# A change to a kernel

A Trainium2 kernel in raw Bass. Each change is traced through the code before it is run; then its result is given, and at the end why.

## The inputs

From the reference program:

~~~python
kernel_name = 'mk_xattn_ffn_d4_seqx_r8_a8e6a6'
~~~

The reference program's inputs, by name, type and shape:

~~~text
x: float32 [4, 512, 128]
ctx_1024: float32 [4, 77, 128]
mask_1xSxS2_ff0: float32 [1, 512, 77]
mask_BxSxS2_bk0: bool [4, 512, 77]
L0_xattn_fm_w: float32 [8, 8]
L0_xattn_fm_b: float32 [8]
L0_xattn_fc_w: float32 [128, 256]
L0_xattn_fc_b: float32 [128]
L0_ffn_Wg: float32 [128, 8]
L0_ffn_Ws1: float32 [128, 256]
L0_ffn_Ws3: float32 [128, 256]
L0_ffn_Ws2: float32 [256, 128]
L0_ffn_We1: float32 [8, 128, 256]
L0_ffn_We3: float32 [8, 128, 256]
L0_ffn_We2: float32 [8, 256, 128]
L1_xattn_Wq: float32 [128, 128]
L1_xattn_bq: float32 [128]
L1_xattn_Wk: float32 [128, 128]
L1_xattn_bk: float32 [128]
L1_xattn_Wv: float32 [128, 128]
L1_xattn_bv: float32 [128]
L1_xattn_Wo: float32 [128, 128]
L1_xattn_bo: float32 [128]
L1_ffn_gate_w: float32 [8, 128]
L1_ffn_gate_b: float32 [8]
L1_ffn_w1: float32 [8, 128, 512]
L1_ffn_b1: float32 [8, 512]
L1_ffn_w2: float32 [8, 512, 128]
L1_ffn_b2: float32 [8, 128]
L2_xattn_kernel_q: float32 [1, 1, 128, 128]
L2_xattn_kernel_k: float32 [1, 1, 128, 128]
L2_xattn_kernel_v: float32 [1, 1, 128, 128]
L2_xattn_bias_q: float32 [128]
L2_xattn_bias_k: float32 [128]
L2_xattn_bias_v: float32 [128]
L2_ffn_W1: float32 [512, 128]
L2_ffn_b1: float32 [512]
L2_ffn_W2: float32 [128, 512]
L2_ffn_b2: float32 [128]
L2_ffn_scale: float32 []
L3_xattn_Wq: float32 [128, 128]
L3_xattn_Wkv: float32 [128, 256]
L3_xattn_Wproj: float32 [128, 128]
L3_xattn_bproj: float32 [128]
L3_ffn_ln1_g: float32 [128]
L3_ffn_ln1_b: float32 [128]
L3_ffn_ln2_g: float32 [128]
L3_ffn_ln2_b: float32 [128]
L3_ffn_wq: float32 [128, 128]
L3_ffn_bq: float32 [128]
L3_ffn_wk: float32 [128, 128]
L3_ffn_bk: float32 [128]
L3_ffn_wv: float32 [128, 128]
L3_ffn_bv: float32 [128]
L3_ffn_wo: float32 [128, 128]
L3_ffn_bo: float32 [128]
L3_ffn_gate_w: float32 [128, 8]
L3_ffn_gate_b: float32 [8]
L3_ffn_w1: float32 [8, 128, 512]
L3_ffn_b1: float32 [8, 512]
L3_ffn_w2: float32 [8, 512, 128]
L3_ffn_b2: float32 [8, 128]
~~~

## The kernel

This version passes the check below. Parts that the changes do not touch are left out, as marked.

~~~python
from contextlib import ExitStack
from itertools import islice
import numpy as np
import concourse.bass as bass
from concourse import mybir
F32 = mybir.dt.float32
F32R = mybir.dt.float32r
BF16 = mybir.dt.bfloat16
U8 = mybir.dt.uint8
I32 = mybir.dt.int32
ALU = mybir.AluOpType
ACT = mybir.ActivationFunctionType
# ... lines 13 to 15 left out
CK = NB * NKP
EPS = 1e-5
BIG = 1e30
# ... lines 19 to 24 stand in the diff
        self.sem, self.by, self.n, self.total, self.place = sem, by, 0, 0, {}
    def __call__(self, *key):
# ... lines 27 to 31 left out
    def at(self, *key):
        return self.sem, self.place[key] if Signal.sure else 0
    def all(self):
        return self.sem, self.total
    def again(self):
        self.n, self.total = 0, self.n
class Waits:
    def __init__(self, e):
        self.e, self.met = e, {}
    def wait_ge(self, sem, value):
        if value and self.met.get(sem.name, 0) < value:
            self.met[sem.name] = value
            self.e.wait_ge(sem, value)
class Blank:
# ... lines 46 to 50 left out
    def value_load(self, *a, **k):
        return 0
class Banks:
# ... lines 54 to 64 left out
    def take_at(self, k, signal, *key):
        free = self.ends.get(k)
        self.ends[k] = (signal, key)
        self.place[signal, key] = k
        return free[0].at(*free[1]) if free else (None, 0)
    def take(self, signal, *key):
        alone = [k for k in self.order if k ^ 1 not in self.order] if self.paired else []
        k = (alone or self.order)[0]
        self.order.remove(k)
        self.order.append(k)
        return k, self.take_at(k, signal, *key)
# ... lines 76 to 80 left out
    def of(self, signal, *key):
        return self.place.get((signal, key), 0)
def weave(*streams):
    def time(k):
        s, n = streams[k], at[k]
        if isinstance(s[1], list):
            return s[1][min(n, len(s[1]) - 1)]
        return n / s[1] + (s[2] if len(s) > 2 else 0)
    at, live = [0] * len(streams), set(range(len(streams)))
    while live:
        k = min(live, key=lambda i: (time(i), i))
        try:
            next(streams[k][0])
            at[k] += 1
        except StopIteration:
            live.remove(k)
def by_turns(*streams):
    live = list(streams)
    while live:
        for s in list(live):
            try:
                next(s)
                yield
            except StopIteration:
                live.remove(s)
def idle(n):
    for _ in range(n):
        yield
def none():
    return iter(())
def program(nc, A, out):
    with ExitStack() as ctx:
        def sb(name, cols, dt=F32):
            return ctx.enter_context(nc.sbuf_tensor(name, [128, cols], dt))
        signals = []
        def signal(name, by=1):
            signals.append(Signal(ctx.enter_context(nc.semaphore(name)), by))
            return signals[-1]
        def mm(e, o, l, r, first=True, last=True):
            return e.matmul(o, l, r, start=first, stop=last, skip_group_check=True)
        PS = ctx.enter_context(nc.psum_tensor("PS", [128, 8, 512], F32))
        X = sb("X", NB * 512)
        Xb = [X[:, 512 * b:512 * b + 512] for b in range(NB)]
        RA = sb("RA", 8192)
        with nc.sbuf_tensor("CX", [128, 10240], F32) as CXt:
            CX = CXt
# ... lines 127 to 130 left out
        RB = sb("RB", 8192)
# ... lines 132 to 141 left out
        OT = sb("OT", 2048)
# ... lines 143 to 169 left out
        ints3 = sb("ints3", 48, I32)
        d3 = [nc.dram_tensor(f"d3{g}", (128 * NT, 128), F32, kind="Internal").ap() for g in range(2)]
        o3 = [nc.dram_tensor(f"o3{g}", (128 * NT, 128), F32, kind="Internal").ap() for g in range(2)]
        d0 = [nc.dram_tensor(f"d0{g}", (128 * NT0, 128), F32, kind="Internal").ap() for g in range(2)]
        o0 = [nc.dram_tensor(f"o0{g}", (128 * NT0, 128), F32, kind="Internal").ap() for g in range(2)]
# ... lines 175 to 225 left out
        xts0 = [RB[:, 3072 + 512 * n:3584 + 512 * n] for n in range(2)]
        G0 = [[RB[:, 4096 + 1024 * b + 512 * n:4608 + 1024 * b + 512 * n] for n in range(2)] for b in range(NB)]
        hid0 = [OT[:, 256 * n:256 * n + 256] for n in range(3)]
        hidT0 = [OT[:, 768 + 256 * n:1024 + 256 * n] for n in range(3)]
        res0 = [CX[:, 1024 + 512 * n:1536 + 512 * n] for n in range(2)]
# ... lines 231 to 233 left out
        C0 = S0[:, 0:128 + 8 * NT0]
        T1 = S0[:, 512:1024]
        raws1 = [OT[:, 0:512], OT[:, 512:1024]]
        outs1 = [OT[:, 1024:1536], OT[:, 1536:2048]]
# ... lines 238 to 244 stand in the diff
            return ap.rearrange("p (t e) -> p t e", t=4)
# ... lines 246 to 260 left out
        a1 = Att(8, r8, one(w1v[:, 0:128]), one(w1v[:, 128:256]), w1v[:, 256:384], one(w1v[:, 384:512]),
# ... lines 262 to 292 left out
        q0x = [signal("f00", 16), signal("f01", 16)]
        q0o = [[signal(f"o0{g}{i}", 16) for i in range(2)] for g in range(2)]
# ... lines 295 to 297 left out
        scored, weighed, finT, finN, outp = signal("scored"), signal("weighed"), signal("finT"), signal("finN"), signal("outp")
        kproj, vproj, logit, up0, down0 = signal("kproj"), signal("vproj"), signal("logit"), signal("up0"), signal("down0")
        capT, capU, capD, pe2 = signal("capT"), signal("capU"), signal("capD"), signal("pe2")
        e3, e0 = signal("e3"), signal("e0")
# ... lines 302 to 304 left out
        mts, ots, a0e = signal("mts"), signal("ots"), signal("a0e")
# ... lines 306 to 308 left out
        route_, glu, mixed, capV, dve2, d3e, masks, gath = (signal("route"), signal("glu"), signal("mixed"), signal("capV"), signal("dve2"),
                                                             signal("d3e"), signal("masks"), signal("gath"))
        d0e, comb = signal("d0e"), signal("comb")
        pinit, rstd, xrow = signal("pinit"), signal("rstd"), signal("xrow")
        banks = Banks(range(8))
# ... lines 314 to 349 left out
        before = {2: 0, 3: 1, 8: 2, 9: 3, 10: 8, 11: 9, 20: 10, 21: 11, 22: 20, 23: 21}
        def mx_free(key):
            return mxT.at(before[key[0]]) if key[0] in before else init.at("mxc")
        def rt_free(key):
            if key[0] == "r":
                return route_.at("p0", 1, "slot", 2 + key[1]) if key[1] < 2 else route_.at("r", key[1] - 2, "w")
# ... lines 356 to 358 left out
            if i < 8:
                return route_.at("p0", 0, "slot", i - 6) if i >= 6 else (None, 0)
            return route_.at("r", i - 18, "w") if i < 22 else onorm.at(i - 2, 3)
        def ot_free(key):
            if key[0] == "s":
# ... lines 364 to 370 stand in the diff
                return outp.at(*(("s", key[1] - 1) if key[1] else (23,)))
            i = key[0]
            return vprep.at("l0", 3) if i == 0 else capU.at(7, 3) if i == 20 else outp.at(3 if i == 8 else i - 1)
        def tensor(e, w):
# ... lines 375 to 387 left out
            def norm(i):
                return none()
            def prepare(a):
# ... lines 391 to 422 left out
            def ahead(i):
                kind, b = units[i]
                a = att[kind]
                w.wait_ge(*banks.take_at(1, hT, i))
# ... lines 427 to 532 left out
            def tail(i):
                kind, b = units[i]
                if kind in att:
                    values(i, 3)
                    yield
                    yield from finish(att[kind], (i,), True)
            def gate(b):
# ... lines 540 to 556 left out
                R = rt[:, 512 * (i % 2):512 * (i % 2) + 448]
# ... lines 558 to 563 left out
            def shared(b):
# ... lines 565 to 584 left out
            def place0(g):
                k, free = banks.take(route_, "p0", g, 1)
                w.wait_ge(*free)
                w.wait_ge(*route_.at(5 + 2 * g, "sums"))
                mm(e, PS[:, k, 0:8], ones[:, :], P0[g][:, 64:72]).then_inc(*e0("count", g))
                banks.hold(k)
# ... lines 591 to 640 stand in the diff
                w.wait_ge(*free)
                w.wait_ge(*normed.at("r", b))
# ... lines 643 to 658 left out
                R = rt[:, 512 * (b % 2):512 * (b % 2) + 512]
# ... lines 660 to 662 left out
            def capacity():
# ... lines 664 to 672 left out
                def up(x):
# ... lines 674 to 679 left out
                def down(x):
# ... lines 681 to 713 left out
            def l2x_back(i):
# ... lines 715 to 725 left out
                P = slot[aslots.of(pe2, i, "o")]
# ... lines 727 to 855 left out
            def route3(b):
# ... lines 857 to 877 left out
                R = rt[:, 512 * (b % 2):512 * (b % 2) + 512]
# ... lines 879 to 969 left out
            def hook(name, places=()):
                if name == "banks":
                    banks.only(places)
                elif name == "self":
                    banks.only(range(4), True)
                elif name == "experts3":
                    banks.only(range(8))
# ... lines 977 to 980 left out
        def scalar(e, w):
# ... lines 982 to 987 left out
            def norm(i):
                return none()
            def prepare(a):
                for c in range(a.nq):
                    yield
                    P = PS[:, banks.of(kact, a.n0, c), 0:CK].rearrange("p (b k) -> p b k", b=4)
# ... lines 994 to 1035 left out
            def ahead(i):
# ... lines 1037 to 1042 left out
                for c in range(a.nq):
                    P = PS[:, 1 - c, :]
# ... lines 1045 to 1067 left out
            def back(i):
# ... lines 1069 to 1077 left out
                elif kind == "l2f":
                    for c in range(4):
                        s, free = aslots.take(pe2, i, "down", c)
                        w.wait_ge(*free)
                        w.wait_ge(*pe2.at(i, "up", c))
                        e.activation(slot[s], PS[:, banks.of(act2, i, "up", c), :], ACT.Gelu, bias=cols[:, 13 + c:14 + c],
                                     scale=1.0).then_inc(*act2(i, "up", c))
# ... lines 1085 to 1099 left out
            def finish(a, key):
                nc2 = NH * a.vd // 128
                yield from idle(4)
                for c in range(nc2):
                    w.wait_ge(*finN.at(*key, c))
                    w.wait_ge(*oc_free(key))
                    e.activation(OC[:, 512 * c:512 * c + 512], PS[:, banks.of(oc, *key, c), :], ACT.Copy).then_inc(*oc(*key, c))
                    yield
                yield
            def tail(i):
                kind, b = units[i]
                if kind in att:
                    yield
                    yield from finish(att[kind], (i,))
            def gate(b):
                i = 4 + b
                yield from turn(i)
                yield from idle(14)
                gv = rt[:, 512 * (i % 2) + 384:512 * (i % 2) + 392]
                w.wait_ge(*route_.at(i, 15))
                e.activation(gv, gv, ACT.Exp, bias=0.0, scale=-1.0).then_inc(*aroute(i))
                yield
                yield
            def shared(b):
                i = 4 + b
                for c in range(2):
                    s, free = aslots.take(down0, i, c)
                    w.wait_ge(*free)
                    w.wait_ge(*up0.at(i, c, 0))
                    e.activation(slot[s], PS[:, banks.of(silu, i, c), :], ACT.Silu).then_inc(*silu(i, c))
# ... lines 1130 to 1166 stand in the diff
                w.wait_ge(*turned.at("r", b))
                e.activation(T1, PS[:, banks.of(aroute, b, "T"), :], ACT.Copy).then_inc(*aroute(b, "T"))
                yield from idle(9)
                E = rt[:, 512 * (b % 2) + 352:512 * (b % 2) + 384]
                w.wait_ge(*route_.at("r", b, 7))
                e.activation(E, E, ACT.Exp).then_inc(*aroute(b, "e"))
                yield from idle(6)
            def capacity():
                def up(x):
                    for c in range(4):
                        if c % 2 == 0:
                            P = slot[(4 * x + c) % 8]
# ... lines 1179 to 1197 left out
            def self_norms(b):
# ... lines 1199 to 1205 left out
                for n, (N, bias_) in enumerate(((QN[b % 2], a4.bq), (KNv[b % 2], a4.bk))):
                    w.wait_ge(*projected.at("n", b, n))
                    if b == 1:
                        w.wait_ge(*finT.at(23, 3))
# ... lines 1210 to 1214 left out
            def first(s):
                w.wait_ge(*projected.at("s", s))
                w.wait_ge(*qs_free(s))
                e.activation(QS[s % 3], PS[:, banks.of(qact, "s", s), :], ACT.Copy).then_inc(*qact("s", s))
# ... lines 1219 to 1261 left out
            def experts3(g):
# ... lines 1263 to 1269 left out
                def up(i):
# ... lines 1271 to 1275 left out
                def middle(i):
# ... lines 1277 to 1286 left out
                def down(i):
# ... lines 1288 to 1300 left out
        def vector(e, w):
# ... lines 1302 to 1324 left out
            def norm(i):
# ... lines 1326 to 1399 left out
            def ahead(i):
                yield from idle(att[units[i][0]].nq + 1)
# ... lines 1402 to 1417 left out
                    e.tensor_scalar(m4, m4.bitcast(F32), 0.0, None, ALU.max).then_inc(*rmax(i, "all"))
# ... lines 1419 to 1459 left out
            def finish(a, key, par, dst, row, x1=None):
                vd, nc2 = a.vd, NH * a.vd // 128
                for j in range(4):
                    O = PS[:, banks.of(onorm, *key, j), :].rearrange("p (h c) -> p h c", c=32)
                    R = den[:, 64 * par + 16 * j:64 * par + 16 * j + 16]
# ... lines 1465 to 1485 left out
            def tail(i):
                kind, b = units[i]
                if kind not in att:
                    return
                values(i, 3)
                yield
                X1 = rt[:, 512 * (i % 2):512 * (i % 2) + 64].rearrange("p (t h) -> p t h", t=4) if kind == "l3x" else None
                yield from finish(att[kind], (i,), i % 2, Xb[b], xrow.at(i), X1)
# ... lines 1494 to 1512 left out
            def gate(b):
# ... lines 1514 to 1516 left out
                R = rt[:, 512 * (i % 2):512 * (i % 2) + 448]
# ... lines 1518 to 1551 left out
                e.tensor_scalar(T[:, 0:4], T[:, 0:4], 3.0, None, ALU.mult).then_inc(*route_(i, 19))
# ... lines 1553 to 1555 left out
                e.tensor_tensor(w0[b].rearrange("p (a t) -> p a t", a=2), gv.rearrange("p (a t) -> p a t", a=2),
                                T[:, 4:8].rearrange("p (o t) -> p o t", o=1).broadcast_to((128, 2, 4)), ALU.mult).then_inc(*route_(i, "w"))
                yield
            def shared(b):
                i = 4 + b
                for c in range(2):
                    P = slot[aslots.of(down0, i, c)]
                    w.wait_ge(*silu.at(i, c))
                    w.wait_ge(*up0.at(i, c, 1))
                    e.tensor_tensor(P, P, PS[:, banks.of(glu, i, c), :], ALU.mult).then_inc(*glu(i, c))
                    yield
                yield
                w.wait_ge(*down0.at(i))
                e.scalar_tensor_tensor(Xb[b], PS[:, banks.of(mixed, i), :], 1.0 / 3.0, Xb[b], ALU.mult, ALU.add).then_inc(*mixed(i))
            def place0(g):
# ... lines 1571 to 1573 left out
                T, te = M0[:, 88:88 + 8 * NT0], M0[:, 272:272 + NT0]
                wide = lambda ap: ap.rearrange("p (o e) -> p o e", o=1).broadcast_to((128, 8, 8))
                yield
                w.wait_ge(*e0.at("count", g))
                w.wait_ge(*ld["c0"].all())
                w.wait_ge(*(route_.at("p0", 0, "te") if g else (None, 0)))
                e.tensor_tensor(v8(cmp_), PS[:, banks.of(route_, "p0", g, 1), 0:8].rearrange("p (e o) -> p e o", o=1).broadcast_to((128, 8, 8)),
                                v8(c_k), ALU.is_gt).then_inc(*route_(*key, 1))
# ... lines 1582 to 1584 left out
                e.tensor_tensor(v8(cmp_), wide(nt), v8(c_low), ALU.mult).then_inc(*route_(*key, 3))
# ... lines 1586 to 1588 left out
                e.tensor_scalar(b128, base, 128.0, -1.0, ALU.mult, ALU.add).then_inc(*route_(*key, 5))
                yield
                for b in (2 * g, 2 * g + 1):
                    R = rt[:, 512 * (b % 2):512 * (b % 2) + 448]
                    C, P = R[:, 32:64], R[:, 312:376].rearrange("p (a x) -> p a x", a=2)
# ... lines 1594 to 1598 left out
                    e.tensor_tensor(P, picks, C.rearrange("p (o x) -> p o x", o=1).broadcast_to((128, 2, 32)), ALU.mult).then_inc(*route_(*key, 7, b))
# ... lines 1600 to 1604 left out
                e.tensor_tensor(v8(T), base.rearrange("p (o e) -> p o e", o=1).broadcast_to((128, NT0, 8)), v8(c_tile), ALU.is_le).then_inc(*route_(*key, 9))
                w.wait_ge(*route_.at(*key, 9))
                e.tensor_reduce(te, v8(T), AX, ALU.add).then_inc(*route_(*key, 10))
                w.wait_ge(*route_.at(*key, 10))
                e.tensor_scalar(te, te, -1.0, None, ALU.add).then_inc(*route_(*key, 11))
# ... lines 1610 to 1642 stand in the diff
                for n in range(2):
                    if n:
                        w.wait_ge(*comb.at("one", b))
                    for t in range(4):
                        x = Xb[b][:, 128 * t:128 * t + 128]
                        m = e.scalar_tensor_tensor(x, G0[b][n][:, 128 * t:128 * t + 128], w0[b][:, 4 * n + t:4 * n + t + 1], x, ALU.mult, ALU.add)
                    m.then_inc(*(comb(b) if n else comb("one", b)))
                yield
            def route(b):
# ... lines 1652 to 1660 left out
                R = rt[:, 512 * (b % 2):512 * (b % 2) + 448]
# ... lines 1662 to 1695 left out
                e.tensor_scalar(C2, psl2, CAP + 0.5, 10000.0, ALU.is_gt, ALU.mult).then_inc(*route_(*key, 10))
# ... lines 1697 to 1699 left out
                e.tensor_tensor(C, C, oh1, ALU.mult).then_inc(*route_(*key, 12))
# ... lines 1701 to 1715 left out
            def capacity():
# ... lines 1717 to 1721 left out
                def up(x):
# ... lines 1723 to 1730 left out
                def down(x):
# ... lines 1732 to 1795 left out
            def route3(b):
                key = ("r3", b)
                R = rt[:, 512 * (b % 2):512 * (b % 2) + 448]
# ... lines 1799 to 1822 left out
            def place3(g):
# ... lines 1824 to 1845 left out
                for b in (2 * g, 2 * g + 1):
                    R = rt[:, 512 * (b % 2):512 * (b % 2) + 448]
# ... lines 1848 to 1867 left out
                e.tensor_copy(ints3[:, 16 * g:16 * g + NT], te).then_inc(*route_(*key, "te"))
# ... lines 1869 to 1879 left out
            def experts3(g):
                def turn3(q):
                    yield
                def up(i):
# ... lines 1884 to 1888 left out
                def middle(i):
# ... lines 1890 to 1899 left out
                def down(i):
# ... lines 1901 to 1916 left out
            def hook(name, *a):
# ... lines 1918 to 1956 left out
        def gpsimd(e, w):
# ... lines 1958 to 1979 left out
            def norm(i):
                kind, b = units[i]
                if kind == "l2x":
                    yield
                yield from layernorm(i % 2, (i,))
                if kind in rows:
                    add_row(Xb[b], rows[kind], (i,))
                if kind == "l2x" and b < 2:
                    gather(b + 2)
            def route(b):
                yield from layernorm(2, ("r", b))
                yield from idle(14)
                H = slot[8 + b % 2]
                w.wait_ge(*route_.at("r", b, "slot"))
                w.wait_ge(*normed.at("r", b))
                w.wait_ge(*ld["zero"].all())
                for t in range(4):
                    e.indirect_dma_start(dbuf, bass.IndirectOffsetOnAxis(ap=ints[:, 4 * b + t:4 * b + t + 1], axis=0),
                                         H[:, 128 * t:128 * t + 128], None, bounds_check=8 * CAP - 1, oob_is_err=False).then_inc(*sc1[b](t))
                yield
# ... lines 2000 to 2024 left out
            def gather3(b):
# ... lines 2026 to 2028 left out
                for t in range(4):
                    e.indirect_dma_start(G3[b][:, 128 * t:128 * t + 128], None, o3[b // 2],
                                         bass.IndirectOffsetOnAxis(ap=ints3[:, 32 + 4 * b + t:33 + 4 * b + t], axis=0),
# ... lines 2032 to 2038 stand in the diff
                    w.wait_ge(*normed.at(4 + b))
                    for t in range(4):
                        for n in range(2):
# ... lines 2042 to 2049 stand in the diff
                for t in range(4):
                    for n in range(2):
                        c = 8 * b + 4 * n + t
# ... lines 2053 to 2059 stand in the diff
                    gather(0)
                    gather(1)
                elif name == "l3x1":
                    w.wait_ge(*ld["l3sel"].all())
                    e.tensor_copy(RR[:, 6144:8192], RB[:, 6144:8192]).then_inc(*pinit("sel"))
# ... lines 2065 to 2070 left out
        def sync(e, w):
# ... lines 2072 to 2091 left out
            def capacity():
                def fetch(x):
                    for q in sc1:
                        w.wait_ge(*q.all())
                    w.wait_ge(*(capT.at(x - 2) if x >= 2 else finT.at(11, 3)))
                    o = raws1[x % 2]
                    e.dma_start(o[:, 0:256].rearrange("p (t d) -> p t d", t=2),
                                dbuf[CAP * x:CAP * x + 256, :].rearrange("(t p) d -> p t d", p=128)).then_inc(*ex[x % 2](x))
                    e.dma_start(o[0:64, 256:384], dbuf[CAP * x + 256:CAP * x + CAP, :]).then_inc(*ex[x % 2](x))
                def down(x):
# ... lines 2102 to 2118 left out
            def experts3(g):
                def fetch(q):
                    n, a = quads[q][1], quads[q][0]
                    w.wait_ge(*q3in[2 * g].all())
                    w.wait_ge(*q3in[2 * g + 1].all())
                    j = 4 * g + q - 2
                    w.wait_ge(*(e3.at("x", j // 4, j % 4) if j >= 0 else weighed.at("s", 11, 3)))
                    e.dma_start(raws3[q % 2][:, 0:128 * n].rearrange("p (t d) -> p t d", t=n),
                                d3[g][a:a + 128 * n, :].rearrange("(t p) d -> p t d", p=128)).then_inc(*q3x[q % 2](g, q))
                def turn3(q):
                    yield
                    if q + 1 < len(quads):
                        fetch(q + 1)
                def down(i):
# ... lines 2133 to 2137 left out
                        e.dma_start(o3[g][a:a + 128 * n, :].rearrange("(t p) d -> p t d", p=128),
                                    slot[6 + q % 2][:, 0:128 * n].rearrange("p (t d) -> p t d", t=n)).then_inc(*q3o[g][q](q))
# ... lines 2140 to 2169 stand in the diff
                w.wait_ge(*resid.at("out", b))
                e.dma_start(out[b].rearrange("(t p) d -> p t d", p=128), Xb[b].rearrange("p (t d) -> p t d", t=4)).then_inc(*fin(b))
                yield
            def hook(name, *a):
                if name == "l0f0":
                    w.wait_ge(*vproj.at("l0", 3))
                    load("l2w", S2[:, :], A["l2_w"])
# ... lines 2177 to 2183 stand in the diff
                    for b in range(NB):
                        w.wait_ge(*comb.at(b))
# ... lines 2186 to 2199 left out
                elif name == "l3x1":
                    w.wait_ge(*dve2.at(19, "w2"))
                    load("c3", C3[:, 0:368], A["c_3"])
                    w.wait_ge(*pe2.at(19, "down"))
# ... lines 2204 to 2238 left out
            order(nothing, nothing, front, nothing, nothing, nothing, nothing, capacity, nothing, nothing, nothing, nothing, maxima, nothing, nothing,
                  nothing, nothing, nothing, experts3, gather3, nothing, nothing, nothing, experts0, nothing, hook)
            w.wait_ge(*fin.all())
        def p3_free(g, step, i):
            if g == 0 and i < 3:
                return weighed.at("s", 15, 3)
            return e3.at(step, *((g, i - 3) if i >= 3 else (g - 1, NT - 3 + i)))
        def x3_free(g, q):
            j = 4 * g + q - 2
            return e3.at("u", j // 4, 4 * (j % 4) + quads[j % 4][1] - 1) if j >= 0 else weighed.at("s", 11, 3)
# ... lines 2249 to 2273 stand in the diff
                    yield from up(i)
                if i % 4 == 1 and i // 4 + 1 < len(quads):
                    yield from turn3(i // 4 + 1)
                if 0 <= i - 1 < NT:
                    yield from middle(i - 1)
                if 0 <= i - 2:
                    yield from down(i - 2)
        def order(norm, ahead, front, back, tail, prepare, route, capacity, l2_prepare, self_norms, first, second, maxima, third, fourth, tail4,
                  route3, place3, experts3, gather3, gate, shared, place0, experts0, gather0, hook):
            FRONT = {"l2x": 3, "l2f": 6}
            BACK = {"l2x": 3, "l2f": 5}
            RING = {8: [4, 5, 6], 9: [1], 12: range(8), 20: [4, 5, 6, 7], 21: [1]}
            def cross(i):
                return 0 <= i < 24 and units[i][0] in att
            def run(i, *more):
                if i in RING:
                    hook("banks", RING[i])
                first = i in (0, 8, 12, 20)
                streams = []
                if cross(i) and first:
                    streams.append((ahead(i), [0.0, 0.01, 0.02]))
                if i < 24:
                    streams.append((front(i), [0.03, 0.25, 0.5, 0.75, 0.95] if cross(i) else FRONT[units[i][0]]))
                if cross(i - 1) and i != 12:
                    streams.append((back(i - 1), [0.06, 0.31, 0.38, 0.56, 0.63, 0.81, 0.88]))
                elif i not in (0, 8, 12):
                    n = BACK[units[i - 1][0]]
                    streams.append((back(i - 1), 2 * n, 0.05) if i == 20 else (back(i - 1), n, 0.2))
                if cross(i - 2) and i not in (12, 13):
                    streams.append((tail(i - 2), [0.12] + [0.15 + 0.05 * n if i >= 10 and i <= 12 else 0.4 + 0.07 * n for n in range(8)]))
                if i < 23 and i != 11:
                    streams.append((norm(i + 1), [0.1, 0.3, 0.32, 0.5, 0.55]))
                    if cross(i + 1) and not i + 1 in (8, 20):
                        streams.append((ahead(i + 1), [0.62, 0.78, 0.84]))
                weave(*streams, *more)
# ... lines 2309 to 2332 stand in the diff
            weave((tail(11), 1))
            hook("l1x")
            weave((route(3), 1))
            weave((capacity(), 1))
            hook("capacity")
            hook("gather")
            hook("l2m")
            hook("masks")
            weave((norm(12), 6), (l2_prepare(), 6), (prepare(a3), 6))
# ... lines 2342 to 2346 left out
            for i in range(19):
                b, g = i // 4, i % 4
                streams = []
# ... lines 2350 to 2386 left out
        with nc.Block() as block:
            @block.sync
            def _(e):
                sync(e, Waits(e))
            @block.gpsimd
            def _(e):
                gpsimd(e, Waits(e))
            @block.scalar
            def _(e):
                scalar(e, Waits(e))
            @block.vector
            def _(e):
                vector(e, Waits(e))
            @block.tensor
            def _(e):
                tensor(e, Waits(e))
        Signal.sure = False
def kernel(**inputs):
# ... lines 2405 to 2411 left out
    part = _np.arange(128) % 32
# ... lines 2413 to 2431 left out
    C = {
# ... lines 2433 to 2481 left out
~~~

## The check

Each version is built for the chip and then run in the instruction-level simulator with its race detector on. The run must end, and the outputs must be finite and agree with the reference within bounds. A version can fail by a data race, a semaphore race, a deadlock, NaN or inf, wrong values, a read of memory that it has not written, or a refusal by the build. The simulator fills memory that was never written with NaN and refuses most reads of bytes that still belong to an earlier tile.

## Change 1, to the kernel above

~~~diff
--- before.py
+++ after.py
@@ -19,6 +19,7 @@
 CAP = 320
 NT = 15
 NT0 = 23
+Q0 = 6
 class Signal:
     sure = False
     def __init__(self, sem, by=1):
@@ -238,7 +239,8 @@
         xts1 = [OC[:, 0:512], OC[:, 512:1024]]
         CP = [(0, 128), (128, 128), (256, 64)]
         quads = [(512 * q, min(4, NT - 4 * q)) for q in range((NT + 3) // 4)]
-        quads0 = [(512 * q, min(4, NT0 - 4 * q)) for q in range((NT0 + 3) // 4)]
+        quads0 = [(g, 512 * q, min(4, NT0 - 4 * q)) for g in range(2) for q in range(Q0)]
+        tiles0 = [(Q0 * g + i // 4, i % 4) for g in range(2) for i in range(NT0)]
         def v8(ap):
             return ap.rearrange("p (a b) -> p a b", b=8)
         def v4(ap):
@@ -364,7 +366,7 @@
                 return finT.at(*(("s", key[1] - 1) if key[1] else (22,)), 3)
             i = key[0]
             if i in before:
-                return e0.at("d", 1, NT0 - 1) if i == 8 else q0o[1][1].all() if i == 9 else finT.at(before[i], 3)
+                return e0.at("d", 2 * NT0 - 1) if i == 8 else q0o[1][1].all() if i == 9 else finT.at(before[i], 3)
             return ld["zero3"].all() if i == 0 else gath.at(3) if i == 20 else (None, 0)
         def oc_free(key):
             if key[0] == "s":
@@ -591,50 +593,52 @@
                 yield
                 yield
                 banks.free(k)
-                yield from idle(4)
-            def experts0(g):
+                yield from idle(11)
+            def experts0():
                 reg = {}
                 def turn0(q):
-                    n = quads0[q][1]
-                    k, free = banks.take(a0e, g, "x", q)
+                    n = quads0[q][2]
+                    k, free = banks.take(a0e, "x", q)
                     w.wait_ge(*free)
-                    w.wait_ge(*q0x[q % 2].at(g, q))
+                    w.wait_ge(*q0x[q % 2].at(q))
                     for t in range(n):
                         m = e.transpose(PS[:, k, 128 * t:128 * t + 128], raws0[q % 2][:, 128 * t:128 * t + 128], ident[:, :])
-                    m.then_inc(*e0("x", g, q))
+                    m.then_inc(*e0("x", q))
                     banks.hold(k)
                     yield
                     banks.free(k)
                 def up(i):
-                    k, free = banks.take(d0e, g, "h", i)
+                    q, t = tiles0[i]
+                    k, free = banks.take(d0e, "h", i)
                     w.wait_ge(*free)
-                    w.wait_ge(*a0e.at(g, "x", i // 4))
-                    w.wait_ge(*route_.at("p0", g, "te"))
-                    reg[i] = e.value_load(ints3[0:1, 24 * g + i:24 * g + i + 1], min_val=0, max_val=7)
-                    mm(e, PS[:, k, :], xts0[i // 4 % 2][:, 128 * (i % 4):128 * (i % 4) + 128], RA[:, bass.ds(reg[i] * 512, 512)]).then_inc(*e0("u", g, i))
+                    w.wait_ge(*a0e.at("x", q))
+                    w.wait_ge(*route_.at("p0", i // NT0, "te"))
+                    c = 24 * (i // NT0) + i % NT0
+                    reg[i] = e.value_load(ints3[0:1, c:c + 1], min_val=0, max_val=7)
+                    mm(e, PS[:, k, :], xts0[q % 2][:, 128 * t:128 * t + 128], RA[:, bass.ds(reg[i] * 512, 512)]).then_inc(*e0("u", i))
                     yield
                 def middle(i):
-                    k, free = banks.take(a0e if i % 2 else d0e, g, "m", i)
+                    k, free = banks.take(a0e if i % 2 else d0e, "m", i)
                     w.wait_ge(*free)
-                    w.wait_ge(*d0e.at(g, "h", i))
+                    w.wait_ge(*d0e.at("h", i))
                     for c in range(2):
                         m = e.transpose(PS[:, k, 128 * c:128 * c + 128], hid0[i % 3][:, 128 * c:128 * c + 128], ident[:, :])
-                    m.then_inc(*e0("m", g, i))
+                    m.then_inc(*e0("m", i))
                     yield
                 def down(i):
-                    q, t = i // 4, i % 4
+                    q, t = tiles0[i]
+                    k = 6 + q % 2
                     if t == 0:
-                        w.wait_ge(*banks.take_at(7, d0e if q % 2 else a0e, g, "o", q))
-                    w.wait_ge(*(a0e if i % 2 else d0e).at(g, "m", i))
+                        w.wait_ge(*banks.take_at(k, d0e if q % 2 else a0e, "o", q))
+                    w.wait_ge(*(a0e if i % 2 else d0e).at("m", i))
                     for c in range(2):
-                        m = mm(e, PS[:, 7, 128 * t:128 * t + 128], hidT0[i % 3][:, 128 * c:128 * c + 128],
+                        m = mm(e, PS[:, k, 128 * t:128 * t + 128], hidT0[i % 3][:, 128 * c:128 * c + 128],
                                RA[:, bass.ds(reg[i] * 256 + (9 * 512 + 128 * c), 128)], c == 0, c == 1)
-                    m.then_inc(*e0("d", g, i))
-                    yield
-                yield from turn0(0)
-                yield from expert_steps0(up, turn0, middle, down)
+                    m.then_inc(*e0("d", i))
+                    yield
+                yield from steps0(up, turn0, middle, down)
             def gather0(b):
-                return idle(2)
+                return idle(5)
             def route(b):
                 yield from idle(4)
                 k, free = banks.take(aroute, b, "T")
@@ -1130,37 +1134,36 @@
                     yield
                 yield
             def place0(g):
-                return idle(6)
-            def experts0(g):
+                return idle(13)
+            def experts0():
                 def turn0(q):
                     yield
-                    n = quads0[q][1]
-                    w.wait_ge(*e0.at("x", g, q))
-                    w.wait_ge(*x0_free(g, q))
-                    e.activation(xts0[q % 2][:, 0:128 * n], PS[:, banks.of(a0e, g, "x", q), 0:128 * n], ACT.Copy).then_inc(*a0e(g, "x", q))
+                    n = quads0[q][2]
+                    w.wait_ge(*e0.at("x", q))
+                    w.wait_ge(*(e0.at("u", tiles0.index((q - 1, 0)) - 1) if q >= 2 else (None, 0)))
+                    e.activation(xts0[q % 2][:, 0:128 * n], PS[:, banks.of(a0e, "x", q), 0:128 * n], ACT.Copy).then_inc(*a0e("x", q))
                 def up(i):
-                    w.wait_ge(*e0.at("u", g, i))
-                    w.wait_ge(*h0_free(g, "m", i))
-                    e.activation(hid0[i % 3], PS[:, banks.of(d0e, g, "h", i), 0:256], ACT.Silu).then_inc(*a0e(g, "s", i))
+                    w.wait_ge(*e0.at("u", i))
+                    w.wait_ge(*(e0.at("m", i - 3) if i >= 3 else finT.at(2, 3)))
+                    e.activation(hid0[i % 3], PS[:, banks.of(d0e, "h", i), 0:256], ACT.Silu).then_inc(*a0e("s", i))
                     yield
                 def middle(i):
                     if i % 2:
-                        w.wait_ge(*e0.at("m", g, i))
-                        w.wait_ge(*h0_free(g, "d", i))
-                        e.activation(hidT0[i % 3], PS[:, banks.of(a0e, g, "m", i), 0:256], ACT.Copy).then_inc(*a0e(g, "m", i))
+                        w.wait_ge(*e0.at("m", i))
+                        w.wait_ge(*(e0.at("d", i - 3) if i >= 3 else finT.at(2, 3)))
+                        e.activation(hidT0[i % 3], PS[:, banks.of(a0e, "m", i), 0:256], ACT.Copy).then_inc(*a0e("m", i))
                     yield
                 def down(i):
                     yield
-                    q, t = i // 4, i % 4
-                    n = quads0[q][1]
+                    q, t = tiles0[i]
+                    n = quads0[q][2]
                     if t == n - 1 and q % 2 == 0:
-                        w.wait_ge(*e0.at("d", g, i))
-                        w.wait_ge(*o0_free(g, q))
-                        e.activation(res0[q % 2][:, 0:128 * n], PS[:, 7, 0:128 * n], ACT.Copy).then_inc(*a0e(g, "o", q))
-                yield from turn0(0)
-                yield from expert_steps0(up, turn0, middle, down)
+                        w.wait_ge(*e0.at("d", i))
+                        w.wait_ge(*o0_free(q))
+                        e.activation(res0[q % 2][:, 0:128 * n], PS[:, 6, 0:128 * n], ACT.Copy).then_inc(*a0e("o", q))
+                yield from steps0(up, turn0, middle, down)
             def gather0(b):
-                return idle(2)
+                return idle(5)
             def route(b):
                 yield from idle(4)
                 w.wait_ge(*(logit.at("r", b - 1) if b else outp.at(3)))
@@ -1610,33 +1613,32 @@
                 w.wait_ge(*route_.at(*key, 11))
                 e.tensor_copy(ints3[:, 24 * g:24 * g + NT0], te).then_inc(*route_(*key, "te"))
                 yield
-                yield
-            def experts0(g):
+                yield from idle(8)
+            def experts0():
                 def turn0(q):
                     yield
                 def up(i):
-                    w.wait_ge(*a0e.at(g, "s", i))
+                    w.wait_ge(*a0e.at("s", i))
                     P = hid0[i % 3]
-                    e.tensor_tensor(P, P, PS[:, banks.of(d0e, g, "h", i), 256:512], ALU.mult).then_inc(*d0e(g, "h", i))
+                    e.tensor_tensor(P, P, PS[:, banks.of(d0e, "h", i), 256:512], ALU.mult).then_inc(*d0e("h", i))
                     yield
                 def middle(i):
                     if i % 2 == 0:
-                        w.wait_ge(*e0.at("m", g, i))
-                        w.wait_ge(*h0_free(g, "d", i))
-                        e.tensor_copy(hidT0[i % 3], PS[:, banks.of(d0e, g, "m", i), 0:256]).then_inc(*d0e(g, "m", i))
+                        w.wait_ge(*e0.at("m", i))
+                        w.wait_ge(*(e0.at("d", i - 3) if i >= 3 else finT.at(2, 3)))
+                        e.tensor_copy(hidT0[i % 3], PS[:, banks.of(d0e, "m", i), 0:256]).then_inc(*d0e("m", i))
                     yield
                 def down(i):
                     yield
-                    q, t = i // 4, i % 4
-                    n = quads0[q][1]
+                    q, t = tiles0[i]
+                    n = quads0[q][2]
                     if t == n - 1 and q % 2:
-                        w.wait_ge(*e0.at("d", g, i))
-                        w.wait_ge(*o0_free(g, q))
-                        e.tensor_copy(res0[q % 2][:, 0:128 * n], PS[:, 7, 0:128 * n]).then_inc(*d0e(g, "o", q))
-                yield from turn0(0)
-                yield from expert_steps0(up, turn0, middle, down)
+                        w.wait_ge(*e0.at("d", i))
+                        w.wait_ge(*o0_free(q))
+                        e.tensor_copy(res0[q % 2][:, 0:128 * n], PS[:, 7, 0:128 * n]).then_inc(*d0e("o", q))
+                yield from steps0(up, turn0, middle, down)
             def gather0(b):
-                yield
+                yield from idle(4)
                 w.wait_ge(*q0g[b].all())
                 w.wait_ge(*mixed.at(4 + b))
                 w.wait_ge(*route_.at(4 + b, "w"))
@@ -2032,7 +2034,7 @@
                                          bounds_check=128 * NT - 1, oob_is_err=False).then_inc(*q3g[b](t))
                 yield from idle(3)
             def place0(g):
-                yield from idle(3)
+                yield from idle(5)
                 w.wait_ge(*ld["zero0"].all())
                 for b in (2 * g, 2 * g + 1):
                     w.wait_ge(*route_.at("p0", g, "slot", b))
@@ -2042,8 +2044,7 @@
                             c = 8 * b + 4 * n + t
                             e.indirect_dma_start(d0[g], bass.IndirectOffsetOnAxis(ap=ints[:, c:c + 1], axis=0),
                                                  H0[b][:, 128 * t:128 * t + 128], None, bounds_check=128 * NT0 - 1, oob_is_err=False).then_inc(*q0in[b](t, n))
-                    yield
-                yield
+                        yield
             def gather0(b):
                 for q in q0o[b // 2]:
                     w.wait_ge(*q.all())
@@ -2053,7 +2054,7 @@
                         e.indirect_dma_start(G0[b][n][:, 128 * t:128 * t + 128], None, o0[b // 2],
                                              bass.IndirectOffsetOnAxis(ap=ints[:, c:c + 1], axis=0),
                                              bounds_check=128 * NT0 - 1, oob_is_err=False).then_inc(*q0g[b](t, n))
-                yield
+                    yield
                 yield
             def hook(name, *a):
                 if name == "gather":
@@ -2140,30 +2141,29 @@
                 fetch(0)
                 yield from turn3(0)
                 yield from expert_steps(lambda i: idle(1), turn3, lambda i: idle(1), down)
-            def experts0(g):
+            def experts0():
                 def fetch(q):
-                    a, n = quads0[q]
+                    g, a, n = quads0[q]
                     w.wait_ge(*q0in[2 * g].all())
                     w.wait_ge(*q0in[2 * g + 1].all())
-                    j = 6 * g + q - 2
-                    w.wait_ge(*(e0.at("x", j // 6, j % 6) if j >= 0 else (None, 0)))
+                    w.wait_ge(*(e0.at("x", q - 2) if q >= 2 else (None, 0)))
                     e.dma_start(raws0[q % 2][:, 0:128 * n].rearrange("p (t d) -> p t d", t=n),
-                                d0[g][a:a + 128 * n, :].rearrange("(t p) d -> p t d", p=128)).then_inc(*q0x[q % 2](g, q))
+                                d0[g][a:a + 128 * n, :].rearrange("(t p) d -> p t d", p=128)).then_inc(*q0x[q % 2](q))
                 def turn0(q):
+                    if q == 0:
+                        fetch(0)
                     yield
                     if q + 1 < len(quads0):
                         fetch(q + 1)
                 def down(i):
                     yield
-                    q, t = i // 4, i % 4
-                    a, n = quads0[q]
+                    q, t = tiles0[i]
+                    g, a, n = quads0[q]
                     if t == n - 1:
-                        w.wait_ge(*(d0e if q % 2 else a0e).at(g, "o", q))
+                        w.wait_ge(*(d0e if q % 2 else a0e).at("o", q))
                         e.dma_start(o0[g][a:a + 128 * n, :].rearrange("(t p) d -> p t d", p=128),
                                     res0[q % 2][:, 0:128 * n].rearrange("p (t d) -> p t d", t=n)).then_inc(*q0o[g][q % 2](q))
-                fetch(0)
-                yield from turn0(0)
-                yield from expert_steps0(lambda i: idle(1), turn0, lambda i: idle(1), down)
+                yield from steps0(lambda i: idle(1), turn0, lambda i: idle(1), down)
             def gather3(b):
                 yield
                 yield
@@ -2177,7 +2177,7 @@
                 elif name == "l1x0":
                     for q in q0in:
                         w.wait_ge(*q.all())
-                    w.wait_ge(*e0.at("d", 1, NT0 - 1))
+                    w.wait_ge(*e0.at("d", 2 * NT0 - 1))
                     load("l1f", w1e, A["l1_w1"].rearrange("e p n -> p e n"))
                     w.wait_ge(*route_.at("p0", 1, "te"))
                     load("l3x", w3[:, 0:512], A["l3x_w"])
@@ -2249,25 +2249,22 @@
         def o3_free(g, q):
             j = 4 * g + q - 2
             return q3o[j // 4][j % 4].all() if j >= 0 else weighed.at("s", 15, 3)
-        def h0_free(g, step, i):
-            j = NT0 * g + i - 3
-            return e0.at(step, j // NT0, j % NT0) if j >= 0 else finT.at(2, 3)
-        def x0_free(g, q):
-            j = 6 * g + q - 2
-            return e0.at("u", j // 6, 4 * (j % 6) + quads0[j % 6][1] - 1) if j >= 0 else (None, 0)
-        def o0_free(g, q):
-            j = 6 * g + q - 2
-            return q0o[j // 6][j % 2].at(j % 6) if j >= 0 else finT.at(3, 3)
-        def expert_steps0(up, turn0, middle, down):
-            for i in range(NT0 + 2):
-                if i < NT0:
+        def o0_free(q):
+            return q0o[(q - 2) // Q0][q % 2].at(q - 2) if q >= 2 else finT.at(3, 3)
+        def steps0(up, turn0, middle, down):
+            yield from turn0(0)
+            for i in range(2 * NT0 + 2):
+                if i < 2 * NT0:
                     yield from up(i)
-                if i % 4 == 1 and i // 4 + 1 < len(quads0):
-                    yield from turn0(i // 4 + 1)
-                if 0 <= i - 1 < NT0:
+                    q, t = tiles0[i]
+                    if t == 1 and q + 1 < len(quads0):
+                        yield from turn0(q + 1)
+                if 0 <= i - 1 < 2 * NT0:
                     yield from middle(i - 1)
                 if 0 <= i - 2:
                     yield from down(i - 2)
+        def place_at(i):
+            return sum(1 for _ in islice(tiles0, i)) + sum(1 for q, t in tiles0[:i] if t == 1 and q + 1 < len(quads0)) + 1 + max(i - 1, 0) + max(i - 2, 0)
         def expert_steps(up, turn3, middle, down):
             for i in range(NT + 2):
                 if i < NT:
@@ -2309,24 +2306,26 @@
             weave((prepare(a0), 7), (norm(0), 5))
             for i in range(4):
                 run(i)
-            gate_at = lambda t, n=1.0: [t + n * x for x in (0.0, 0.03, 0.1, 0.15, 0.16, 0.17, 0.18, 0.19, 0.2, 0.21, 0.22, 0.23, 0.24, 0.25, 0.26,
-                                                            0.27, 0.42, 0.46)]
+            gate_at = lambda t, n=1.0: [t + n * x for x in (0.0, 0.04, 0.14, 0.17, 0.18, 0.19, 0.2, 0.21, 0.22, 0.23, 0.24, 0.25, 0.26, 0.27, 0.28,
+                                                            0.29, 0.48, 0.52)]
             hook("banks", [1])
             weave((back(3), [0.06, 0.31, 0.38, 0.56, 0.63, 0.81, 0.88]), (tail(2), [0.12] + [0.4 + 0.07 * n for n in range(8)]),
-                  (norm(5), [0.01, 0.06, 0.07, 0.2, 0.25]), (gate(0), gate_at(0.03)), (gate(1), gate_at(0.5)))
+                  (norm(5), [0.01, 0.06, 0.07, 0.2, 0.25]), (gate(0), gate_at(0.03, 0.9)), (gate(1), gate_at(0.51, 0.85)))
             hook("l0f0")
             hook("banks", [1, 4, 5, 6, 7])
-            weave((place0(0), [0.0, 0.02, 0.04, 0.06, 0.1, 0.12]), (tail(3), [0.08 + 0.05 * n for n in range(9)]),
-                  (norm(6), [0.1, 0.14, 0.16, 0.24, 0.26]), (gate(2), gate_at(0.45)), (shared(0), [0.05, 0.12, 0.22]),
-                  (shared(1), [0.25, 0.32, 0.42]), (norm(7), [0.55, 0.6, 0.62, 0.72, 0.75]), (shared(2), [0.62, 0.7, 0.85]))
-            hook("banks", range(7))
-            weave((experts0(0), 75), (gate(3), gate_at(0.02, 0.5)), (shared(3), [0.1, 0.13, 0.18]), (place0(1), [0.3 + 0.02 * n for n in range(6)]))
-            rest = experts0(1)
-            weave((islice(rest, 44), 44), (by_turns(gather0(0), gather0(1)), [0.02, 0.03, 0.3, 0.5, 0.55]), (prepare(a1), 6),
-                  (norm(8), [0.55, 0.6, 0.62, 0.8, 0.85]))
+            weave((place0(0), [0.0, 0.02, 0.06, 0.1, 0.12, 0.13, 0.2, 0.27, 0.34, 0.41, 0.48, 0.85, 0.9]),
+                  (tail(3), [0.04 + 0.05 * n for n in range(9)]), (norm(6), [0.03, 0.06, 0.065, 0.18, 0.2]), (gate(2), gate_at(0.35)),
+                  (shared(0), [0.05, 0.12, 0.22]), (shared(1), [0.28, 0.38, 0.6]), (norm(7), [0.52, 0.55, 0.56, 0.75, 0.78]))
+            tiles = experts0()
+            part = lambda a, b: (islice(tiles, place_at(b) - place_at(a) if b < 2 * NT0 else None), place_at(b) - place_at(a))
+            hook("banks", range(6))
+            weave(part(0, 23), (gate(3), gate_at(0.02, 0.3)), (shared(2), [0.25, 0.28, 0.36]), (shared(3), [0.6, 0.65, 0.75]),
+                  (place0(1), [0.22, 0.24, 0.26, 0.28, 0.3] + [0.31 + 0.05 * n for n in range(8)]))
+            weave(part(23, 36), (by_turns(gather0(0)), [0.2, 0.25, 0.3, 0.35, 0.8]), (prepare(a1), 6),
+                  (gather0(1), [0.45, 0.5, 0.55, 0.95, 1.2]), (norm(8), [0.81, 0.84, 0.85, 0.97, 0.98]))
             for i in range(8, 12):
-                run(i, *({8: [(rest, 31)], 9: [(by_turns(gather0(2), gather0(3)), [0.02, 0.03, 0.05, 0.55])], 10: [(route(0), 20, 0.4)],
-                          11: [(route(1), 20, 0.4)]}[i]))
+                run(i, *({8: [part(36, 46)], 9: [(gather0(2), [0.01, 0.02, 0.03, 0.04, 0.4]), (gather0(3), [0.06, 0.07, 0.08, 0.09, 0.9])],
+                          10: [(route(0), 20, 0.4)], 11: [(route(1), 20, 0.4)]}[i]))
                 hook({9: "l1x0"}.get(i, ""))
             weave((back(11), [0.06, 0.31, 0.38, 0.56, 0.63, 0.81, 0.88]), (tail(10), [0.05 * n for n in range(9)]), (route(2), 20, 0.45))
             hook("banks", range(8))
~~~

### Trace

1. The hunks, in order.
 - `Q0 = 6` is added.
 - `quads0` becomes 12 triples and `tiles0` 46 pairs.
 - `ot_free` uses `e0.at("d", 2 * NT0 - 1)`.
 - Tensor: `experts0()` takes one run of 46 tiles, output bank `k = 6 + q % 2` instead of 7, and idles change.
 - Scalar: global keys, even quads read `PS[:, 6, ...]`, inline waits for xts0/hid0/hidT0.
 - Vector: the same, with odd quads on bank 7; `gather0` idles more.
 - GpSimd: more yields in `place0` and `gather0`.
 - Sync: fetch and store use global q on `q0x`, `q0o`.
 - Helpers: `h0_free` and `x0_free` go, `o0_free(q)`, `steps0` and `place_at` come.
 - Schedule: `hook("banks", range(6))`, parts 0-23, 23-36 and 36-46, the last inside `run(8)`.

2. Shapes. `min(4, NT0 - 4 * q)` gives 4,4,4,4,4,3 per group, 23 tiles each. `tiles0[22]` is (5,2), `tiles0[23]` is (6,0), `tiles0[45]` is (11,2). Quad 5 ends at t == 2 = n-1, so its store fires. `c = 24 * (i // NT0) + i % NT0` gives 0..22 and 24..46, the columns that `ints3[:, 24 * g:24 * g + NT0]` writes. Each load waits for `route_.at("p0", i // NT0, "te")`. The indices are consistent.

3. Yield counts. Do all four engines agree on a split by `islice`? `turn0` yields once on each, also on sync and vector; `up`, `middle` and `down` yield once on each. `place_at(i)` counts i ups, the turns at t == 1, 1 for `turn0(0)`, i-1 middles and i-2 downs. For i = 0 it gives 1, so part(0,23) stops one yield short of tile 23. The last part has `None` and drains the rest. The engines shift together, so nothing breaks there.

4. GpSimd passes some stand-in for `experts0`, now called with no argument. In sync's `order(...)` the name `nothing` stands both for `place0`, called with g, and for `l2_prepare`, called bare. It therefore takes both forms. GpSimd's own call is left out.

5. Buffer reuse.
 - xts0: quad q waits for `e0.at("u", tiles0.index((q - 1, 0)) - 1)`, the last tile of quad q-2. For q = 2 that is index 4 - 1 = 3; for q = 6, index((5,0)) = 20, so tile 19, the last of quad 4. Right.
 - hid0: written for tile i after transpose i-3, three buffers. Right.
 - raws0: fetch q waits for `e0.at("x", q - 2)`. Right.
 - res0: `q0o[(q - 2) // Q0][q % 2].at(q - 2)`; q = 6 gives q0o[0][0] at key 4, which the store of quad 4 increments. q = 7 gives q0o[0][1] at key 5. Right.

6. Bank 6 in the first two parts. `hook("banks", range(6))` leaves 0..5 to `banks.take`, and `take_at(k, ...)` with k in {6, 7} is the only experts use of those. For quad 0, `take_at(6, a0e, "o", 0)` waits for whichever user `ends[6]` records. Quad 2 waits for `a0e("o", 0)`. No rotation member overlaps.

7. Bank 6 in the third part. `run(8, part(36, 46))` begins with `if i in RING: hook("banks", RING[i])`, and `RING` has `8: [4, 5, 6]`, which the diff does not alter. From here `take` rotates over 4, 5 and 6. Before the change the output bank was 7, outside that set; now even quads use 6, inside it. Is an even quad left in this part? Quad 10 has tiles `tiles0[39]`..`tiles0[42]` (23+16 to 23+19). Part 36-46 holds them all.

8. Tensor order around quad 10, by `steps0`:
 - step 41: up(41), middle(40), down(39), where t == 0 gives `take_at(6, a0e, "o", 10)`, so `ends[6] = (a0e, ("o", 10))`.
 - step 42: up(42), middle(41), down(40).
 - step 43: up(43), middle(42), down(41).
 - step 44: up(44), middle(43), down(42).
 Between down(39) and down(42) come up(42), middle(41), up(43), middle(42), up(44) and middle(43), each a `banks.take`. `take_at` does not change `order`, and `take` moves its bank to the end, so three takes in a row over [4, 5, 6] must reach 6. Takes by other streams only bring it sooner.

9. Could a hold keep 6 out? `turn0(11)` is called at t == 1 of quad 10, tile 40, in step 40. It holds its bank for one yield and frees it before middle(39). That is before down(39). The bodies of `only`, `hold` and `free` are left out, but the printed call names bank 6 in the ring and no printed line removes it.

10. What does the taker wait for? `free = self.ends.get(k)` is (a0e, ("o", 10)), and `w.wait_ge(*free)` blocks the tensor queue until scalar's `a0e("o", 10)`. Scalar issues that only at `t == n - 1`, tile 42, after `w.wait_ge(*e0.at("d", 42))`. The increment `e0("d", 42)` is on down(42), behind the blocked wait in tensor's own stream. `at` returns the recorded place in the final build, so the value is a real future count. No other increment fills it: a0e increments are issued in the scalar program's order, so those after "o", 10 come behind the same blocked wait.

11. Would a race come first? The wait on the previous owner stands in front of the overwrite, so the up or transpose on bank 6 is never issued over the open sums. Nothing earlier in the printed lines is unordered. Scalar reads bank 6 after `e0("d", i)` and vector reads bank 7 likewise, and the next `take_at` waits for each copy.

12. Weighing: indices, yields and buffer waits close. The output bank 6 collides with `RING[8]`, whatever the timing, and makes tensor and scalar wait on each other within `run(8)`. The forecast is a deadlock in the tensor stream at the first take of bank 6 after down(39). The only doubt is the unseen body of `Banks.only`.

Verdict before the run: it deadlocks (chance of passing: 5 in 100).

### Result

The version deadlocked.

~~~text
DeadlockException: Deadlock detected!
simulate(): machine quiescent with 24 timeline(s) still parked — deadlock:
  core 0 I-1300: parked on SemWait { wait: SyncWait { sync_type: semaphore, id: 195, ant_name: Some("e0"), wait_mode: sem_ge_imm, wait_value: Some(120), wait_reg: None }, receive_overhead_ns: 8 }
  core 0 I-130: parked on SemWait { wait: SyncWait { sync_type: semaphore, id: 211, ant_name: Some("a0e"), wait_mode: sem_ge_imm, wait_value: Some(71), wait_reg: None }, receive_overhead_ns: 0 }
  core 0 I-3495: parked on SemWait { wait: SyncWait { sync_type: semaphore, id: 211, ant_name: Some("a0e"), wait_mode: sem_ge_imm, wait_value: Some(72), wait_reg: None }, receive_overhead_ns: 7 }
[cut]
~~~

## Trying a fix

The cut message leaves the `a0e` waits at 71 and 72 and the `e0` wait at 120. Counting scalar's increments in order up to `a0e("o", 8)` gives 37 of "s", 11 of "x", 18 of "m" and 5 of "o", which is 71. By the same count 120 is `e0("m", 35)` and 72 is `a0e("s", 37)`. So quad 8 is caught before quad 10: `run(8)` brings bank 6 back while down(34) is outstanding. Tensor's middle(35) takes bank 6 and waits for the copy of quad 8, which needs down(34) behind it; scalar waits for middle(35). Changed line: `k = 6 + q % 2`. Quads 8 and 10 need a bank outside `RING[8]`. Bank 7 leaves three rotating banks; shrinking the ring to two could starve takes during `turn0`'s hold.

~~~diff
--- before.py
+++ after.py
@@ -242,4 +242,5 @@
         quads0 = [(g, 512 * q, min(4, NT0 - 4 * q)) for g in range(2) for q in range(Q0)]
         tiles0 = [(Q0 * g + i // 4, i % 4) for g in range(2) for i in range(NT0)]
+        obank0 = [6 + q % 2 if q < 8 else 7 for q in range(2 * Q0)]
         def v8(ap):
             return ap.rearrange("p (a b) -> p a b", b=8)
@@ -628,5 +629,5 @@
                 def down(i):
                     q, t = tiles0[i]
-                    k = 6 + q % 2
+                    k = obank0[q]
                     if t == 0:
                         w.wait_ge(*banks.take_at(k, d0e if q % 2 else a0e, "o", q))
@@ -1161,5 +1162,5 @@
                         w.wait_ge(*e0.at("d", i))
                         w.wait_ge(*o0_free(q))
-                        e.activation(res0[q % 2][:, 0:128 * n], PS[:, 6, 0:128 * n], ACT.Copy).then_inc(*a0e("o", q))
+                        e.activation(res0[q % 2][:, 0:128 * n], PS[:, obank0[q], 0:128 * n], ACT.Copy).then_inc(*a0e("o", q))
                 yield from steps0(up, turn0, middle, down)
             def gather0(b):
~~~

Bank 6 last holds quad 6, copied well before `run(8)`, so ring takes of it find a finished owner. Quads 8 to 11 follow one another on bank 7; each `take_at` waits for the previous copy, which both copying engines issue one step before it is needed, as in the version before the change. Quads 0 to 7 still alternate. The remaining risk is a second fault in the rescheduled gathers or in `run(9)` that the deadlock hid. Chance of passing: 86 in 100.

The patched version deadlocked.

~~~text
DeadlockException: Deadlock detected!
simulate(): machine quiescent with 56 timeline(s) still parked — deadlock:
  core 0 I-1363: parked on SemWait { wait: SyncWait { sync_type: semaphore, id: 181, ant_name: Some("weighed"), wait_mode: sem_ge_imm, wait_value: Some(17), wait_reg: None }, receive_overhead_ns: 4 }
  core 0 I-144: parked on SemWait { wait: SyncWait { sync_type: semaphore, id: 234, ant_name: Some("comb"), wait_mode: sem_ge_imm, wait_value: Some(6), wait_reg: None }, receive_overhead_ns: 0 }
  core 0 I-3553: parked on SemWait { wait: SyncWait { sync_type: semaphore, id: 234, ant_name: Some("comb"), wait_mode: sem_ge_imm, wait_value: Some(6), wait_reg: None }, receive_overhead_ns: 7 }
  core 0 I-3554: parked on DeviceAcquire { device: Engine { engine: DVE, component: WAIT_STAGE }, role: OTHER, parts: DeviceParts { mask: 65535, mode: 0 } }
[cut]
~~~

### A second try, on top of the first

The first fault is gone: the printed lines park nothing on `a0e` or `e0`, and a fault that it hid shows. `comb` counts two per `gather0`, so 6 is `comb(2)`. I-3553 waits for it with an instruction behind it in the DVE wait stage: vector waits for an increment only vector makes. In `run(9)`, vector's `gather0(2)` now idles four steps and combines at the fifth place, 0.4, while `norm(10)` starts at 0.1 and likely waits for `comb(2)` before reading `Xb[2]`. The old list combined at 0.05. I-144 is likely sync's loop over `comb.at(b)`; `weighed` 17 likely follows, the rest being cut. The combine must precede 0.1. Moving its place suffices. `gather0(0)` at 0.8 precedes `norm(8)` at 0.81; `gather0(1)` and `gather0(3)` finish a weave early.

~~~diff
--- before.py
+++ after.py
@@ -2326,5 +2326,5 @@
                   (gather0(1), [0.45, 0.5, 0.55, 0.95, 1.2]), (norm(8), [0.81, 0.84, 0.85, 0.97, 0.98]))
             for i in range(8, 12):
-                run(i, *({8: [part(36, 46)], 9: [(gather0(2), [0.01, 0.02, 0.03, 0.04, 0.4]), (gather0(3), [0.06, 0.07, 0.08, 0.09, 0.9])],
+                run(i, *({8: [part(36, 46)], 9: [(gather0(2), [0.01, 0.02, 0.03, 0.04, 0.05]), (gather0(3), [0.06, 0.07, 0.08, 0.09, 0.9])],
                           10: [(route(0), 20, 0.4)], 11: [(route(1), 20, 0.4)]}[i]))
                 hook({9: "l1x0"}.get(i, ""))
~~~

Vector combines batch 2 at 0.05, ahead of every step of `norm(10)`. GpSimd issues that batch's gathers at 0.01 to 0.04, after stores that `run(8)` has already issued, so vector's wait is served. Batch 3 keeps 0.9, before `norm(11)` in `run(10)`. The risk is an unseen vector step between 0.05 and 0.1 that GpSimd needs earlier, or another hidden fault later; the former place 0.05 speaks against the first. Chance of passing: 85 in 100.

The patched version passed the check.

The pass confirms that the schedule place was the last fault the check sees, and the patch cures both faults; the patched version was not run on a chip. That `norm(10)` waits for `comb(2)` rests on left-out lines. Given up: quads 8 to 11 no longer alternate banks, and `gather0(2)` combines at 0.05 instead of 0.4. `RING[8]` is another place to mend.

## Why change 1 failed

A wait must not depend on later work of its own queue; the rule comes from the code. Before the change the output used bank 7, outside every set in force while experts ran, so no rotating take met an open sum. For the second fault: a stream's places in `weave` fix each queue's order, so an increment must stand before the same queue's wait for it. Formerly `by_turns` put batch 2's combine at 0.05, before `norm(10)`. A chip would hang as well: the same waits are in its instruction streams, and the Trainium skill's page on debugging hangs names unsatisfiable semaphore waits as a cause.

The trace in hindsight. The forecast of a deadlock was right. Step 7 decided it by setting `RING[8]` against the new output bank.

Step 7 was incomplete. Its sentence "Quad 10 has tiles" is true, but quad 8 was still open, since `down(34)` runs in this part. Steps 8 to 10 therefore follow a later collision than the one met.

Step 12, "at the first take of bank 6 after down(39)", is false: tensor had made 119 `e0` increments when it stopped, whereas 130 precede `up(40)`. The awaited increment was `a0e("o", 8)`, not `a0e("o", 10)`.

The trace missed the second deadlock, in `run(9)`. Step 3 counted yields, but no step set the new places of `gather0(2)` against those of `norm(10)`.

Steps 4 and 9 rested on left-out lines (`order` on gpsimd, `Banks.only`). The runs fit the reading that the ring really admits bank 6.

To carry over. When a fixed output bank is moved, compare it with every set given to the rotating allocator while an accumulation is open there, starting with the group already open when the set changes. When a stream's places in a schedule are moved, compare them with every stream on the same queue that waits for its increments, directly or through another queue.
